# A change to a kernel

A Trainium2 kernel in raw Bass. Each change is traced through the code before it is run; then its result is given, and at the end why.

## The inputs

From the reference program:

~~~python
kernel_name = 'mk_gnn_preln_d2_gnn_r8_861c34'
~~~

The reference program's inputs, by name, type and shape:

~~~text
x: float32 [6250, 128]
src: int32 [206250]
dst: int32 [206250]
edge_attr_64: float32 [206250, 64]
L0_gnn_W: float32 [128, 128]
L1_gnn_W1: float32 [320, 256]
L1_gnn_b1: float32 [256]
L1_gnn_W2: float32 [256, 128]
L1_gnn_b2: float32 [128]
L1_gnn_U1: float32 [256, 256]
L1_gnn_b3: float32 [256]
L1_gnn_U2: float32 [256, 128]
L1_gnn_b4: float32 [128]
L1_gnn_gamma: float32 [128]
L1_gnn_beta: float32 [128]
~~~

## The kernel

This version passes the check below. Parts that the changes do not touch are left out, as marked.

~~~python
from contextlib import ExitStack
import concourse.bass as bass
import numpy as np
from concourse import mybir
F32 = mybir.dt.float32
F32R = mybir.dt.float32r
BF16 = mybir.dt.bfloat16
I32 = mybir.dt.int32
I16 = mybir.dt.int16
ALU = mybir.AluOpType
ACT = mybir.ActivationFunctionType
AX = mybir.AxisListType
P = 128
N = 6250
E = 206250
D = 128
# ... lines 17 to 19 left out
BLOCKS = -(-N // P)
NPAD = BLOCKS * P
TW = 2
# ... lines 23 to 25 left out
U = 8
HALF = U // 2
REAL = TILES + BLOCKS - 1
ITERS = -(-REAL // U)
CHUNKS = -(-ITERS * U // P)
SPAD = CHUNKS * P
SLOTS = U * TW
# ... lines 33 to 38 left out
UB = 4
UNITS = -(-BLOCKS // UB)
LAST = BLOCKS - (UNITS - 1) * UB
# ... lines 42 to 54 left out
def gnn_program(nc, x, step_src_dst, dst_rows, row_last, tile_last, ef_t, W, W1, b1, W2, b2, U1, b3,
# ... lines 56 to 63 left out
    ctx = ExitStack()
    def sem(name):
        return ctx.enter_context(nc.semaphore(name))
    def place(stack, name, shape, dt):
        return stack.enter_context(nc.sbuf_tensor(name, shape, dt))
    def blocks_table(engine, row, first, count, most):
        _, values = nc.values_load_multi_w_load_instructions(
            row[0:1, bass.ds(first, count)], engines=[engine.engine], min_val=0, max_val=most,
            skip_runtime_bounds_check_because="clamped where it is written")
        return values
    with ctx:
        ident = place(ctx, "ident", [P, P], F32)
        iota_n = place(ctx, "iota_n", [P, P], F32)
        iota_p = place(ctx, "iota_p", [P, 1], F32)
        step_rows = place(ctx, "step_rows", [P, SPAD], I32)
        c_row, t_row = step_rows[0:1, :], step_rows[32:33, :]
        idx16 = place(ctx, "idx16", [P, SPAD, TW], I16)
        relc = place(ctx, "relc", [P, SPAD, TW], BF16)
        idx_cur = place(ctx, "idx_cur", [P, SLOTS], I32)
        dis = place(ctx, "dis", [P, BLOCKS], F32)
        degree = place(ctx, "degree", [P, 2, BLOCKS], F32)
        mean = place(ctx, "mean", [P, BLOCKS], F32)
        rstd = place(ctx, "rstd", [P, BLOCKS], F32)
        eps_t = place(ctx, "eps_t", [P, 1], F32)
        power = place(ctx, "power", [P, UB], F32)
        b3_col = place(ctx, "b3_col", [P, 2], F32)
        b2_col = place(ctx, "b2_col", [P, 1], F32)
        gam_bc = place(ctx, "gam_bc", [P, D], F32)
        with ExitStack() as area:
# ... lines 93 to 110 left out
            last_i = place(area, "last_i", [P, TILES], I32)
            lastf = place(area, "lastf", [P, SPAD], F32)
            iota_s = place(area, "iota_s", [P, SPAD], F32)
            stair = place(area, "stair", [P, SPAD], BF16)
            ones = place(area, "ones", [P, P], BF16)
            small = place(area, "small", [P, 8], F32)
            step_col = place(area, "step_col", [P, CHUNKS], F32)
            c_col = place(area, "c_col", [P, CHUNKS], F32)
            t_col = place(area, "t_col", [P, CHUNKS], F32)
            t_idx = place(area, "t_idx", [P, CHUNKS], I32)
            step_i = place(area, "step_i", [P, CHUNKS, 2, TILE], I32)
            srcf = place(area, "srcf", [P, CHUNKS, TILE], F32)
        with ExitStack() as area:
            w2_sb = place(area, "w2_sb", [P, 2, D], F32)
            u1_sb = place(area, "u1_sb", [P, 2, H], F32)
            u2_sb = place(area, "u2_sb", [P, 2, D], F32)
            deg_in = [place(area, f"deg_in{i}", [P, 2, UB * P], F32) for i in range(2)]
# ... lines 128 to 134 stand in the diff
            zsq = place(area, "zsq", [P, UB, D], F32)
            zn = [place(area, f"zn{i}", [P, UB, D], F32) for i in range(2)]
            out_sb = [place(area, f"out_sb{i}", [P, UB, D], F32) for i in range(2)]
            zmean = place(area, "zmean", [P, BLOCKS], F32)
            zvar = place(area, "zvar", [P, BLOCKS], F32)
            zrstd = place(area, "zrstd", [P, BLOCKS], F32)
        bhl = place(ctx, "bhl", [P, BLOCKS, 2, H], F32R)
        with ExitStack() as area:
            xh = place(area, "xh", [P, BLOCKS, D], F32)
            sum0 = place(area, "sum0", [P, BLOCKS, D], F32)
        sum1 = place(ctx, "sum1", [P, BLOCKS, 2, P], F32)
        with ExitStack() as area:
            relf = place(area, "relf", [P, CHUNKS, TILE], F32)
            relb_rows = place(area, "relb_rows", [P, CHUNKS, TILE], BF16)
        with ExitStack() as area:
            onehot_0 = [place(area, f"onehot_0{i}", [P, HALF * TW, P], F32) for i in range(2)]
            g0 = place(area, "g0", [P, SLOTS, D], F32)
        with ExitStack() as area:
            w_sb = place(area, "w_sb", [P, D], F32)
            w1ab = place(area, "w1ab", [P, 2, H], F32)
            b1_bc = place(area, "b1_bc", [P, H], F32)
            b4_bc = place(area, "b4_bc", [P, D], F32)
            beta_bc = place(area, "beta_bc", [P, D], F32)
            h2 = [place(area, f"h2{i}", [P, UB, D], F32) for i in range(2)]
            h2b = [place(area, f"h2b{i}", [P, UB, D], F32) for i in range(2)]
            h2t = [place(area, f"h2t{i}", [P, UB, P], F32) for i in range(2)]
            t0 = [place(area, f"t0{i}", [P, UB, D], F32) for i in range(2)]
            t0t = place(area, "t0t", [P, UB, P], F32)
            t1 = [place(area, f"t1{i}", [P, UB, D], F32) for i in range(2)]
            a_out = [place(area, f"a_out{i}", [P, UB, H], F32) for i in range(2)]
            squared = place(area, "squared", [P, UB, D], F32)
        with ExitStack() as area:
# ... lines 167 to 175 left out
        bank = [ctx.enter_context(nc.psum_tensor(f"bank{i}", [P, 512], F32)) for i in range(8)]
        def width(n):
            return UB if n < UNITS - 1 else LAST
        def of(n):
            return slice(n * UB, n * UB + width(n))
        def nodes(n):
            return slice(n * UB * P, (n * UB + width(n)) * P)
        def pair_of(ap, blocks):
            return ap[:, 0:(blocks.stop - blocks.start) * H].rearrange("p (b h) -> p b h", h=H)
        def setup():
# ... lines 186 to 196 left out
            x_stats, x_mean, x_var, x_std, x_rstd, x_norm = (
                sem("x_" + k) for k in ("stats", "mean", "var", "std", "rstd", "norm"))
# ... lines 199 to 206 left out
            def group(g):
                return slice(g * GB, (g + 1) * GB)
            with nc.Block() as block:
                @block.sync
                def _(sp):
                    sp.dma_start(last_c[:], row_last).then_inc(row_last_in, 16)
                    sp.dma_start(last_i[:], tile_last.to_broadcast([P, TILES])).then_inc(tile_last_in, 16)
                    for g in range(GROUPS):
                        sp.dma_start(xh[:, group(g)], x[g * GB * P:(g + 1) * GB * P, :].rearrange("(b p) f -> p b f", p=P)).then_inc(x_in[g], 16)
                    sp.wait_ge(relf_ready, 2)
                    sp.dma_start(rel_dram.rearrange("(k p) e -> p k e", p=P), relb_rows[:]).then_inc(rel_stored, 16)
                    for g in range(GROUPS):
                        sp.wait_ge(y_ready, g + 1)
                        sp.dma_start(y_dram[g * GB * P:(g + 1) * GB * P, :].rearrange("(b p) f -> p b f", p=P),
                                     sum0[:, group(g), :]).then_inc(y_stored, 16)
# ... lines 222 to 227 left out
                def _(pool):
# ... lines 229 to 234 left out
                    def row_gathers(g):
                        for b in range(g * GB, (g + 1) * GB):
                            nc.gpsimd.indirect_dma_start(row_dst[:, b, :], None, dst_rows, bass.IndirectOffsetOnAxis(
# ... lines 238 to 241 left out
                    for k in range(CHUNKS):
                        nc.gpsimd.indirect_dma_start(flat(step_i[:, k]), None, step_src_dst, bass.IndirectOffsetOnAxis(
# ... lines 244 to 247 left out
                def _(act):
                    for b in range(BLOCKS):
                        if b % GB == 0:
                            act.wait_ge(x_in[b // GB], 16)
                        last = nc.scalar.activation(sum0[:, b, :], xh[:, b, :], ACT.Copy, accum_out=mean[:, b:b + 1])
                    last.then_inc(x_stats, 1)
                    act.wait_ge(x_mean, 1)
                    for b in range(BLOCKS):
                        last = nc.scalar.activation(sum0[:, b, :], xh[:, b, :], ACT.Square, bias=mean[:, b:b + 1],
# ... lines 257 to 259 left out
                    nc.scalar.activation(rstd[:], rstd[:], ACT.Sqrt, bias=eps_t[:], scale=1.0 / D).then_inc(x_std, 1)
# ... lines 261 to 268 left out
                    for b in range(BLOCKS):
                        last = nc.scalar.activation(sum0[:, b, :], xh[:, b, :], ACT.Relu, bias=mean[:, b:b + 1],
# ... lines 271 to 278 left out
                def _(dve):
# ... lines 280 to 297 left out
                    link(nc.vector.tensor_scalar(small[:, 0:1], iota_p[:], float(P), float(P), ALU.mult, ALU.add))
                    link(nc.vector.tensor_scalar(lastf[:, 0:TILES], lastf[:, 0:TILES], small[:, 0:1], None, ALU.is_lt))
                    link(nc.vector.tensor_reduce(small[:, 1:2], lastf[:, 0:TILES], AX.X, ALU.add))
                    link(nc.vector.tensor_tensor(small[:, 2:3], small[:, 1:2], iota_p[:], ALU.add))
                    dve.wait_ge(iotas, 5)
                    nc.vector.tensor_scalar(stair[:], iota_s[:], small[:, 2:3], None, ALU.is_gt).then_inc(stair_ready, 1)
                    dve.wait_ge(below_sum, 1)
                    nc.vector.tensor_copy(row_idx[:], bank[5][:, 0:BLOCKS]).then_inc(row_known, 1)
                    nc.vector.tensor_copy(rowf[:], bank[5][:, 0:BLOCKS])
                    dve.wait_ge(stair_sums, row_banks + 1)
                    link(nc.vector.tensor_scalar(c_col[:], bank[4][:, 0:CHUNKS], float(BLOCKS - 1), None, ALU.min))
                    link(nc.vector.tensor_tensor(t_col[:], step_col[:], c_col[:], ALU.subtract))
                    link(nc.vector.tensor_scalar(t_idx[:], t_col[:], float(TILES - 1), None, ALU.min))
                    link(nc.vector.tensor_scalar(c_col[:], c_col[:], -float(P), None, ALU.mult))
                    link(nc.vector.tensor_scalar(t_col[:], t_col[:], float(TILES - 1), -4.0 * NPAD, ALU.is_gt, ALU.mult))
                    link(nc.vector.tensor_tensor(c_col[:], c_col[:], t_col[:], ALU.add))
                    dve.sem_inc(steps_known, 1)
                    nc.vector.tensor_scalar(shift[:], iota_n[:], 1.0, iota_p[:], ALU.add, ALU.is_equal)
                    nc.vector.tensor_scalar(wrap[:], iota_n[:], float(1 - P), iota_p[:], ALU.add, ALU.is_equal).then_inc(constants, 1)
                    for k in range(row_banks):
                        w = min(512, SPAD - 512 * k)
                        at = slice(512 * k, 512 * k + w)
# ... lines 320 to 325 stand in the diff
                    dve.wait_ge(relf_ready, 1)
                    nc.vector.tensor_copy(relb_rows[:], relf[:]).then_inc(relf_ready, 1)
                    def search(g):
# ... lines 329 to 336 stand in the diff
                    link(nc.vector.reciprocal(rstd[:], rstd[:]))
                    nc.vector.tensor_tensor(mean[:], mean[:], rstd[:], ALU.mult).then_inc(x_rstd, 1)
                    for g in range(GROUPS - 4, GROUPS - 1):
                        search(g)
                    dve.wait_ge(x_norm, 1)
                    nc.vector.tensor_tensor(xh[:], xh[:], sum0[:], ALU.add)
                    search(GROUPS - 1)
                    dve.wait_ge(searched, GROUPS)
                    nc.vector.scalar_tensor_tensor(first[:, 0:BLOCKS], rowf[:], float(P), inrow[:], ALU.mult, ALU.add).then_inc(first_ready, 1)
                    dve.wait_ge(next_ready, 1)
                    link(nc.vector.tensor_tensor(count[:], bank[6][:, 0:BLOCKS], first[:, 0:BLOCKS], ALU.subtract))
                    nc.vector.tensor_scalar(dis[:], count[:], 1.0, 1.0, ALU.add, ALU.max).then_inc(deg_ready, 1)
                    link(nc.vector.tensor_scalar(degree[:, 0], count[:], 1.0, None, ALU.max))
                    link(nc.vector.reciprocal(degree[:, 0], degree[:, 0]))
                    nc.vector.tensor_scalar(degree[:, 1], count[:], 1.0, None, ALU.min).then_inc(degree_ready, 1)
                    dve.wait_ge(deg_root, 1)
                    link(nc.vector.reciprocal(dis[:], dis[:]))
                    for g in range(GROUPS):
                        nc.vector.tensor_tensor(sum0[:, group(g)], sum0[:, group(g)], per_block(dis[:, group(g)], D), ALU.mult).then_inc(y_ready, 1)
# ... lines 356 to 386 left out
        def layer0():
# ... lines 388 to 391 left out
            with nc.Block() as block:
# ... lines 393 to 396 left out
                def _(act):
                    for h in range(2):
                        indices(h, h * HALF, idx_ready)
                    with act.Fori(0, ITERS - 1) as i:
                        for h in range(2):
                            act.wait_ge(scattered, U * i + (U + (h + 1) * HALF))
                            indices(h, U * i + (U + h * HALF), idx_ready)
                @block.vector
                def _(dve):
                    dve.sem_inc(accumulated, RING)
                    def body(i, last):
                        for h in range(2):
                            if not (last and h == 1):
                                onehots(onehot_0[1 - h], U * i + (h + 1) * HALF, onehot_ready)
                            c = blocks_table(dve, c_row, U * i + h * HALF, HALF, BLOCKS - 1)
                            for j in range(HALF):
                                u = h * HALF + j
                                dve.wait_ge(scattered, U * i + (U + u + 1))
                                dve.wait_ge(accumulated, U * i + (RING + u))
                                blk = sum0[:, bass.ds(c[j], 1), :]
                                nc.vector.tensor_tensor(blk, blk, bank[u % RING][:, 0:D].unsqueeze(1),
                                                        ALU.add).then_inc(accumulated, 1)
# ... lines 419 to 423 left out
                def _(pe):
                    pe.sem_inc(scattered, U)
                    with pe.Fori(0, ITERS) as i:
                        for u in range(U):
                            if u % HALF == 0:
                                pe.wait_ge(onehot_ready, 2 * i + (u // HALF + 1))
                            pe.wait_ge(accumulated, U * i + (u + 1))
# ... lines 431 to 435 left out
        def gathers(pool, g, table, idx_ready, scattered, begun):
            with pool.Fori(0, ITERS) as i:
                for u in range(U):
                    if u % HALF == 0:
                        pool.wait_ge(idx_ready, 2 * i + (u // HALF + 1))
                    pool.wait_ge(scattered, U * i + (u + 1))
                    pool.sem_inc(begun, 1)
                    for w in range(TW):
                        j = TW * u + w
                        nc.gpsimd.indirect_dma_start(
                            g[:, j, :], None, table,
                            bass.IndirectOffsetOnAxis(ap=idx_cur[:, j:j + 1], axis=0)).then_inc(gathered[j], 16)
        def indices(h, step, idx_ready):
            at = slice(h * HALF * TW, (h + 1) * HALF * TW)
            nc.scalar.copy(idx_cur[:, at], flat(idx16[:, bass.ds(step, HALF), :])).then_inc(idx_ready, 1)
        def onehots(to, step, ready):
            rel = flat(relc[:, bass.ds(step, HALF), :])
            nc.vector.tensor_tensor(to[:], per_block(rel, P), per_column(iota_n[:], HALF * TW), ALU.is_equal).then_inc(ready, 1)
        def middle():
            weights = sem("mid_weights")
            (scaled, turned, turned_out, multiplied, tanhed, x1_ready, mean_ready, squares_ready, var_ready, rstd_ready,
             shift_ready, normed, x1b_ready, h2b_ready, h2_turned, h2t_ready) = (
                sem("mid_" + k) for k in ("scaled", "turned", "turned_out", "multiplied", "tanhed", "x1_ready", "mean_ready",
                                          "squares_ready", "var_ready", "rstd_ready", "shift_ready", "normed", "x1b_ready",
# ... lines 460 to 464 left out
            def pairs(n):
                return [(2 * n + q, slice(2 * q, min(2 * q + 2, width(n)))) for q in range(-(-width(n) // 2))]
# ... lines 467 to 472 left out
            def pipeline(*stages):
                for i in range(-1, UNITS + 3):
                    for stage, lag in stages:
                        if 0 <= i - lag < UNITS:
                            stage(i - lag)
            with nc.Block() as block:
                @block.sync
                def _(sp):
# ... lines 481 to 485 left out
                    def store_rows(n):
                        b = n % 2
                        sp.wait_ge(x1b_ready, n + 1)
                        sp.dma_start(x1_dram[:, nodes(n)], flat(xh[:, of(n)])).then_inc(x1_stored, 16)
# ... lines 490 to 497 left out
                    pipeline((store_rows, 2), (store_a, 3), (store_h2t, 2))
# ... lines 499 to 504 left out
                def _(pool):
                    def scale(n):
                        if n >= 2:
                            pool.wait_ge(turned, n - 1)
                        nc.gpsimd.tensor_tensor(t0[n % 2][:, 0:width(n)], sum0[:, of(n)], per_block(dis[:, of(n)], D),
                                                ALU.mult).then_inc(scaled, 1)
                    def residuals(n):
                        pool.wait_ge(normed, n + 1)
                        pool.wait_ge(weights, 80)
                        nc.gpsimd.tensor_tensor(xh[:, of(n)], xh[:, of(n)], per_column(beta_bc[:], width(n)), ALU.add).then_inc(x1b_ready, 1)
                        if n >= 2:
                            pool.wait_ge(h2b_stored[n % 2], stores(n - 2))
                        nc.gpsimd.tensor_tensor(h2b[n % 2][:, 0:width(n)], h2[n % 2][:, 0:width(n)],
                                                per_column(b4_bc[:], width(n)), ALU.add).then_inc(h2b_ready, 1)
                    def invert(n):
                        pool.wait_ge(var_ready, n + 1)
                        nc.gpsimd.tensor_tensor(rstd[:, of(n)], rstd[:, of(n)], power[:, 0:width(n)], ALU.pow).then_inc(rstd_ready, 1)
                        pool.wait_ge(rstd_ready, n + 1)
                        nc.gpsimd.tensor_tensor(mean[:, of(n)], mean[:, of(n)], rstd[:, of(n)], ALU.mult).then_inc(shift_ready, 1)
                    pipeline((scale, -1), (residuals, 2), (invert, 1))
                @block.scalar
                def _(act):
# ... lines 527 to 536 left out
                    def squares(n):
                        act.wait_ge(mean_ready, n + 1)
                        if n >= 1:
                            act.wait_ge(squares_ready, n)
                        for k in range(width(n)):
                            b = n * UB + k
                            last = nc.scalar.activation(squared[:, k, :], xh[:, b, :], ACT.Square, bias=mean[:, b:b + 1],
                                                        accum_out=rstd[:, b:b + 1])
                        last.then_inc(squares_ready, 1)
                    def split_b(n):
                        for m, blocks in pairs(n):
                            act.wait_ge(b_made, m + 1)
                            nc.scalar.copy(bhl[:, n * UB + blocks.start:n * UB + blocks.stop, 0, :], pair_of(b_bank(m), blocks)).then_inc(b_high, 1)
# ... lines 550 to 555 left out
                    def norm(n):
                        act.wait_ge(shift_ready, n + 1)
                        if n >= 2:
                            act.wait_ge(h2_turned, n - 1)
                            act.wait_ge(h2b_ready, n - 1)
                        for k in range(width(n)):
                            b = n * UB + k
                            last = nc.scalar.activation(h2[n % 2][:, k, :], xh[:, b, :], ACT.Relu, bias=mean[:, b:b + 1],
                                                        scale=rstd[:, b:b + 1])
                        last.then_inc(normed, 1)
                    pipeline((tanh, 1), (turn_out, 0), (squares, 1), (split_b, 3), (turn_h2_out, 2), (norm, 1))
                @block.vector
                def _(dve):
                    link = Chain(dve, dve_done)
                    def residual(n):
                        dve.wait_ge(tanhed, n + 1)
                        nc.vector.tensor_tensor(xh[:, of(n)], xh[:, of(n)], t1[n % 2][:, 0:width(n)], ALU.add).then_inc(x1_ready, 1)
# ... lines 573 to 578 stand in the diff
                            if n >= 2:
                                dve.wait_ge(a_stored[n % 2], stores(n - 2))
                            nc.vector.tensor_tensor(a_out[n % 2][:, blocks], pair_of(a_bank(m), blocks),
                                                    per_column(b1_bc[:], blocks.stop - blocks.start), ALU.add).then_inc(a_ready, 1)
                    def variance(n):
                        dve.wait_ge(squares_ready, n + 1)
                        nc.vector.tensor_scalar(rstd[:, of(n)], rstd[:, of(n)], 1.0 / D, EPS, ALU.mult, ALU.add).then_inc(var_ready, 1)
                    def b_rest(n):
                        for m, blocks in pairs(n):
                            at = slice(n * UB + blocks.start, n * UB + blocks.stop)
                            dve.wait_ge(b_high, m + 1)
# ... lines 590 to 596 stand in the diff
                    def turn(source, to, n, done):
                        for k in range(width(n)):
                            last = nc.tensor.transpose(bank[to][:, k * P:(k + 1) * P], source[n % 2][:, k, :], ident[:])
                        last.then_inc(done, 1)
                    def turn_sums(n):
                        pe.wait_ge(scaled, n + 1)
                        if n >= 1:
                            pe.wait_ge(turned_out, n)
                        turn(t0, 0, n, turned)
                    def by_w1(n):
                        pe.wait_ge(h2t_ready, n + 1)
                        for m, blocks in pairs(n):
                            for part, (to, made) in enumerate(((a_bank(m), a_made), (b_bank(m), b_made))):
                                if part == 0 and m >= 2:
                                    pe.wait_ge(a_ready, m - 1)
                                if part == 1 and m >= 3:
                                    pe.wait_ge(b_low, m - 2)
# ... lines 614 to 631 left out
                    pipeline((turn_sums, 0), (by_w1, 3), (turn_h2, 2), (by_w, 0))
        def layer1():
# ... lines 634 to 646 left out
            w1c_in, w1c_high, w1c_ready, zeroed = sem("l1_w1c_in"), sem("l1_w1c_high"), sem("l1_w1c_ready"), sem("l1_zeroed")
            pre_bank, sum_bank = bank[0:RING], bank[RING:2 * RING]
            low = slice(ED, P)
            with nc.Block() as block:
                @block.sync
                def _(sp):
                    rel_flat = rel_dram.rearrange("(o s) e -> o (s e)", o=1)
                    def load(h, step):
                        sp.dma_start(relb[h][:].rearrange("p s e -> p (s e)"),
                                     rel_flat[:, bass.ds(step * TILE, HALF * TILE)].to_broadcast([P, HALF * TILE])).then_inc(rel_loaded[h], 16)
                        t = blocks_table(sp, t_row, step, HALF, TILES - 1)
                        for j in range(HALF):
                            for part in (slice(0, ED), low):
                                sp.dma_start(ef[h][part, j, :], ef_t[bass.ds(t[j], 1)].rearrange("o k e -> (o k) e")).then_inc(ef_loaded[h], 16)
                    for part in (slice(0, ED), low):
# ... lines 662 to 665 left out
                    sp.dma_start(b2_col[:], b2).then_inc(update_weights, 16)
                    sp.dma_start(gam_bc[:], gamma.to_broadcast([P, D])).then_inc(update_weights, 16)
                    with sp.Fori(0, ITERS - 1) as i:
                        for h in range(2):
                            sp.wait_ge(ef_split, 2 * i + (h + 1))
                            load(h, U * i + (U + h * HALF))
# ... lines 672 to 676 left out
                def _(act):
# ... lines 678 to 686 left out
                    def body(i, last):
                        for u in range(U):
                            act.wait_ge(added, U * i + (RING + u + 1))
                            nc.scalar.activation(g1[:, TW * u:TW * u + TW, :], g1[:, TW * u:TW * u + TW, :], ACT.Gelu).then_inc(gelued, 1)
                            if u % HALF == HALF - 1 and not last:
                                indices(u // HALF, U * i + (U + u + 1 - HALF), idx_ready)
                                round_ef(u // HALF, i + 2)
                    with act.Fori(0, ITERS - 1) as i:
                        body(i, False)
                    body(ITERS - 1, True)
                @block.vector
                def _(dve):
                    dve.sem_inc(added, RING)
                    dve.sem_inc(accumulated, RING)
                    def onehots_t(h, loads):
                        dve.wait_ge(rel_loaded[h], 16 * loads)
                        nc.vector.tensor_scalar(onehot_t[h][:], relb[h][:], iota_p[:], None, ALU.is_equal).then_inc(onehot_t_ready, 1)
                    def split_ef(h, halves):
                        dve.wait_ge(ef_high, halves)
                        nc.vector.tensor_tensor(ef_hl[h][low], ef[h][low], ef_hl[h][low], ALU.subtract).then_inc(ef_split, 1)
                    def add(i, u):
                        s = TW * (u % U)
                        for j in range(s, s + TW):
                            dve.wait_ge(gathered[j], 16 * i + (before + 16 * (u // U + 1)))
                        dve.wait_ge(pre_ready, U * i + (u + 1))
# ... lines 712 to 725 stand in the diff
                                if more and j == 0:
                                    onehots_t(1 - h, i + (1 + h))
# ... lines 728 to 742 stand in the diff
                @block.tensor
                def _(pe):
                    pe.sem_inc(scattered, U)
                    pe.wait_ge(w1c_ready, 1)
                    def pre(i, u, c):
                        pe.wait_ge(added, U * i + (u + 1))
                        if u % HALF == 0:
                            pe.wait_ge(onehot_t_ready, 2 * i + (u // HALF + 1))
                            pe.wait_ge(ef_split, 2 * i + (u // HALF + 1))
                        h = (u // HALF) % 2
                        for w in range(TW):
                            to = pre_bank[u % RING][:, w * H:(w + 1) * H]
                            feats = ef_hl[h][:, u % HALF, w * P:(w + 1) * P]
                            hot = onehot_t[h][:, TW * (u % HALF) + w, :]
                            for part in range(2):
                                nc.tensor.matmul(to, feats, w1c_hl[:, part, :], start=part == 0, stop=False)
                            for part in range(2):
                                last = nc.tensor.matmul(to, hot, bhl[:, bass.ds(c, 1), part, :].rearrange("p o h -> p (o h)"),
                                                        start=False, stop=part == 1)
                        last.then_inc(pre_ready, 1)
                    def scatter(i, u):
                        pe.wait_ge(gelued, U * i + (u + 1))
                        if u % HALF == 0:
                            pe.wait_ge(onehot_ready, 2 * i + (u // HALF + 1))
                        pe.wait_ge(accumulated, U * i + (u + 1))
                        for a in range(2):
                            for w in range(TW):
                                last = nc.tensor.matmul(sum_bank[u % RING][:, a * P:(a + 1) * P],
                                                        g1[:, TW * u + w, a * P:(a + 1) * P],
                                                        onehot_1[u // HALF][:, TW * (u % HALF) + w, :], start=w == 0, stop=w == TW - 1)
                        last.then_inc(scattered, 1)
                    def body(i, last):
                        for u in range(U):
                            if u % HALF == 0:
                                c = blocks_table(pe, c_row, U * i + (u + LAG), HALF, BLOCKS - 1)
                            scatter(i, u)
                            if not (last and u + LAG >= U):
                                pre(i, u + LAG, c[u % HALF])
                    c = blocks_table(pe, c_row, 0, LAG, BLOCKS - 1)
                    for u in range(LAG):
                        pre(0, u, c[u])
                    with pe.Fori(0, ITERS - 1) as i:
                        body(i, False)
# ... lines 786 to 794 stand in the diff
                [sem(f"up_{k}{i}") for i in range(2)] for k in ("deg_loaded", "h2t_loaded", "h2b_loaded", "x1_loaded", "stored"))
            def transfers(n):
                return 16 * (n // 2 + 1)
            def pipeline(*stages):
                for i in range(-3, UNITS + 3):
                    for stage, lag in stages:
                        if 0 <= i - lag < UNITS:
                            stage(i - lag)
            with nc.Block() as block:
                @block.sync
                def _(sp):
                    sp.dma_start(w2_sb[:], W2.rearrange("(a f) h -> f a h", a=2)).then_inc(weights, 16)
                    sp.dma_start(u1_sb[:], U1.rearrange("(a f) h -> f a h", a=2)).then_inc(weights, 16)
                    sp.dma_start(u2_sb[:], U2.rearrange("(a f) h -> f a h", a=2)).then_inc(weights, 16)
                    def load_degrees(n):
                        if n >= 2:
                            sp.wait_ge(agg_ready, n - 1)
                        sp.dma_start(deg_in[n % 2][:, :, 0:width(n) * P],
                                     degree_dram[:, nodes(n)].rearrange("(o k) n -> o k n", o=1).to_broadcast([P, 2, width(n) * P])).then_inc(deg_loaded[n % 2], 16)
                    def load_h2t(n):
                        if n >= 2:
                            sp.wait_ge(hid_ready, 2 * (n - 1))
                        sp.dma_start(h2t_in[n % 2][:, 0:width(n) * P], h2t_dram[:, nodes(n)]).then_inc(h2t_loaded[n % 2], 16)
                    def load_rows(n):
                        if n >= 2:
                            sp.wait_ge(z_ready, n - 1)
                        sp.dma_start(flat(h2b_in[n % 2][:, 0:width(n)]), h2b_dram[:, nodes(n)]).then_inc(h2b_loaded[n % 2], 16)
                        if n >= 2:
                            sp.wait_ge(out_ready, n - 1)
                        sp.dma_start(flat(x1_in[n % 2][:, 0:width(n)]), x1_dram[:, nodes(n)]).then_inc(x1_loaded[n % 2], 16)
                    def store(n):
                        sp.wait_ge(out_ready, n + 1)
                        full = min(width(n), N // P - n * UB)
                        if full:
                            first = n * UB * P
                            sp.dma_start(out[first:first + full * P, :].rearrange("(b p) f -> p b f", p=P),
                                         out_sb[n % 2][:, 0:full, :]).then_inc(stored[n % 2], 16)
                        if full < width(n):
                            rows = N - N // P * P
                            sp.dma_start(out[N - rows:N, :], out_sb[n % 2][0:rows, full, :]).then_inc(stored[n % 2], 16)
                    assert LAST == 1
                    pipeline((load_degrees, -2), (load_h2t, -2), (load_rows, -1), (store, 2))
                    for n in (UNITS - 2, UNITS - 1):
# ... lines 838 to 849 stand in the diff
                        pool.wait_ge(rstd_ready, n + 1)
                        nc.gpsimd.tensor_tensor(zmean[:, of(n)], zmean[:, of(n)], zrstd[:, of(n)], ALU.mult).then_inc(shift_ready, 1)
                    def finish(n):
                        pool.wait_ge(gained, n + 1)
                        pool.wait_ge(x1_loaded[n % 2], transfers(n))
                        if n >= 2:
# ... lines 856 to 862 stand in the diff
                    def aggregate(n):
                        at = slice(0, width(n) * P)
                        if n >= 2:
                            dve.wait_ge(hid_ready, 2 * (n - 1))
                        dve.wait_ge(deg_loaded[n % 2], transfers(n))
# ... lines 868 to 875 stand in the diff
                        dve.wait_ge(h2b_loaded[n % 2], transfers(n))
                        if n >= 2:
                            dve.wait_ge(normed, n - 1)
                        nc.vector.tensor_tensor(flat(zz[n % 2][:, 0:w]), bank[6 + n % 2][:, 0:w * D], flat(h2b_in[n % 2][:, 0:w]),
                                                ALU.add).then_inc(z_ready, 1)
                        dve.wait_ge(z_ready, n + 1)
                        link(nc.vector.tensor_reduce(zmean[:, of(n)], zz[n % 2][:, 0:w], AX.X, ALU.add))
                        nc.vector.tensor_scalar(zmean[:, of(n)], zmean[:, of(n)], -1.0 / D, None, ALU.mult).then_inc(zmean_ready, 1)
                    def variance(n):
                        dve.wait_ge(squares_ready, n + 1)
                        nc.vector.tensor_scalar(zvar[:, of(n)], zvar[:, of(n)], 1.0 / D, EPS, ALU.mult, ALU.add).then_inc(var_ready, 1)
                    def gain(n):
# ... lines 888 to 894 stand in the diff
                        w = width(n)
                        if n >= 2:
                            act.wait_ge(upd_ready, n - 1)
                        for a in range(2):
                            act.wait_ge(hid_ready, 2 * n + a + 1)
                            last = nc.scalar.activation(flat(hidt[n % 2][:, a, 0:w]), bank[2 + 2 * a + n % 2][:, 0:w * P], ACT.Gelu, bias=b3_col[:, a:a + 1])
                        last.then_inc(hid_out, 1)
                    def squares(n):
                        act.wait_ge(zmean_ready, n + 1)
                        if n >= 1:
                            act.wait_ge(squares_ready, n)
                        for k in range(width(n)):
                            b = n * UB + k
                            last = nc.scalar.activation(zsq[:, k, :], zz[n % 2][:, k, :], ACT.Square, bias=zmean[:, b:b + 1],
                                                        accum_out=zvar[:, b:b + 1])
                        last.then_inc(squares_ready, 1)
                    def norm(n):
                        act.wait_ge(shift_ready, n + 1)
                        if n >= 2:
                            act.wait_ge(out_ready, n - 1)
                        for k in range(width(n)):
                            b = n * UB + k
# ... lines 917 to 923 stand in the diff
                        if n >= 2:
                            pe.wait_ge(agg_ready, n - 1)
                        for a in range(2):
                            last = nc.tensor.matmul(bank[n % 2][:, 0:width(n) * P], w2_sb[:, a, :], sum1[:, of(n), a, :], start=a == 0, stop=a == 1)
                        last.then_inc(agg_made, 1)
                    def by_u1(n):
                        pe.wait_ge(h2t_loaded[n % 2], transfers(n))
                        if n >= 2:
                            pe.wait_ge(hid_out, n - 1)
                        at = slice(0, width(n) * P)
                        for a in range(2):
                            to = bank[2 + 2 * a + n % 2][:, at]
                            nc.tensor.matmul(to, u1_sb[:, 0, a * P:(a + 1) * P], h2t_in[n % 2][:, at], start=True, stop=False)
                            if a == 0:
                                pe.wait_ge(agg_ready, n + 1)
                            nc.tensor.matmul(to, u1_sb[:, 1, a * P:(a + 1) * P], aggt[n % 2][:, at], start=False, stop=True).then_inc(hid_ready, 1)
                    def by_u2(n):
                        pe.wait_ge(hid_out, n + 1)
                        if n >= 2:
                            pe.wait_ge(z_ready, n - 1)
# ... lines 944 to 946 left out
                        last.then_inc(upd_ready, 1)
                    pe.wait_ge(weights, 48)
                    pipeline((by_w2, -1), (by_u2, 1), (by_u1, 0))
# ... lines 950 to 997 left out
~~~

## The check

Each version is built for the chip and then run in the instruction-level simulator with its race detector on. The run must end, and the outputs must be finite and agree with the reference within bounds. A version can fail by a data race, a semaphore race, a deadlock, NaN or inf, wrong values, a read of memory that it has not written, or a refusal by the build. The simulator fills memory that was never written with NaN and refuses most reads of bytes that still belong to an earlier tile.

## Change 1, to the kernel above

~~~diff
--- before.py
+++ after.py
@@ -128,7 +128,6 @@
             h2b_in = [place(area, f"h2b_in{i}", [P, UB, D], F32) for i in range(2)]
             h2t_in = [place(area, f"h2t_in{i}", [P, UB * P], F32) for i in range(2)]
             x1_in = [place(area, f"x1_in{i}", [P, UB, D], F32) for i in range(2)]
-            bias2 = [place(area, f"bias2{i}", [P, UB * P], F32) for i in range(2)]
             aggt = [place(area, f"aggt{i}", [P, UB * P], F32) for i in range(2)]
             hidt = [place(area, f"hidt{i}", [P, 2, UB, P], F32) for i in range(2)]
             zz = [place(area, f"zz{i}", [P, UB, D], F32) for i in range(2)]
@@ -320,6 +319,8 @@
                         link(nc.vector.tensor_scalar(c_row[:, at], bank[k][0:1, 0:w], float(BLOCKS - 1), None, ALU.min))
                         link(nc.vector.tensor_tensor(lastf[32:33, 0:w], iota_s[32:33, at], bank[k][32:33, 0:w], ALU.subtract))
                         link(nc.vector.tensor_scalar(t_row[:, at], lastf[32:33, 0:w], float(TILES - 1), 0.0, ALU.min, ALU.max))
+                    dve.wait_ge(x_stats, 1)
+                    nc.vector.tensor_scalar(mean[:], mean[:], -1.0 / D, None, ALU.mult).then_inc(x_mean, 1)
                     dve.wait_ge(steps_in, 16 * CHUNKS)
                     nc.vector.tensor_copy(srcf[:], step_i[:, :, 0, :]).then_inc(srcf_ready, 1)
                     nc.vector.tensor_tensor(relf[:], step_i[:, :, 1, :], per_block(c_col[:], TILE), ALU.add).then_inc(relf_ready, 1)
@@ -329,8 +330,6 @@
                         dve.wait_ge(row_dst_in[g], 16 * GB)
                         link(nc.vector.tensor_tensor(before[:, group(g)], row_dst[:, group(g)], per_block(node[:, group(g)], P), ALU.is_lt))
                         nc.vector.tensor_reduce(inrow[:, group(g)], before[:, group(g)], AX.X, ALU.add).then_inc(searched, 1)
-                    dve.wait_ge(x_stats, 1)
-                    nc.vector.tensor_scalar(mean[:], mean[:], -1.0 / D, None, ALU.mult).then_inc(x_mean, 1)
                     for g in range(GROUPS - 4):
                         search(g)
                     dve.wait_ge(x_std, 1)
@@ -573,6 +572,9 @@
                         dve.wait_ge(x1_ready, n + 1)
                         link(nc.vector.tensor_reduce(mean[:, of(n)], xh[:, of(n)], AX.X, ALU.add))
                         nc.vector.tensor_scalar(mean[:, of(n)], mean[:, of(n)], -1.0 / D, None, ALU.mult).then_inc(mean_ready, 1)
+                    def zero(n):
+                        dve.wait_ge(scaled, n + 1)
+                        nc.vector.memset(sum0[:, of(n)], 0.0)
                     def take_a(n, which):
                         for m, blocks in pairs(n)[which]:
                             dve.wait_ge(a_made, m + 1)
@@ -590,7 +592,7 @@
                             nc.vector.tensor_tensor(bhl[:, at, 1, :], pair_of(b_bank(m), blocks), bhl[:, at, 0, :],
                                                     ALU.subtract).then_inc(b_low, 1)
                     dve.wait_ge(weights, 80)
-                    pipeline((residual, 1), (lambda n: take_a(n, slice(0, 1)), 3), (variance, 1),
+                    pipeline((zero, 0), (residual, 1), (lambda n: take_a(n, slice(0, 1)), 3), (variance, 1),
                              (lambda n: take_a(n, slice(1, 2)), 3), (b_rest, 3))
                 @block.tensor
                 def _(pe):
@@ -712,14 +714,14 @@
                         g = flat(g1[:, s:s + TW, :])
                         nc.vector.tensor_tensor(g, g, pre_bank[u % RING][:], ALU.add).then_inc(added, 1)
                     def body(i, last):
+                        c = blocks_table(dve, c_row, U * i, U, BLOCKS - 1)
                         for h in range(2):
                             more = not (last and h == 1)
-                            c = blocks_table(dve, c_row, U * i + h * HALF, HALF, BLOCKS - 1)
                             for j in range(HALF):
                                 u = h * HALF + j
                                 dve.wait_ge(scattered, U * i + (U + u + 1))
                                 dve.wait_ge(accumulated, U * i + (RING + u))
-                                blk = sum1[:, bass.ds(c[j], 1)].rearrange("p o a n -> p o (a n)")
+                                blk = sum1[:, bass.ds(c[u], 1)].rearrange("p o a n -> p o (a n)")
                                 nc.vector.tensor_tensor(blk, blk, sum_bank[u % RING][:, 0:H].unsqueeze(1), ALU.add).then_inc(accumulated, 1)
                                 if not (last and u + LAG >= U):
                                     add(i, u + LAG)
@@ -728,15 +730,15 @@
                                     split_ef(1 - h, 2 * i + (h + 2))
                                 if more and j == 1:
                                     onehots(onehot_1[1 - h], U * i + (h + 1) * HALF, onehot_ready)
+                    nc.vector.memset(xh[:], 0.0).then_inc(zeroed, 1)
+                    dve.wait_ge(zeroed, 1)
                     dve.wait_ge(w1c_high, 1)
                     nc.vector.tensor_tensor(w1c_hl[:, 1, :], w1c[:], w1c_hl[:, 0, :], ALU.subtract).then_inc(w1c_ready, 1)
                     onehots_t(0, 1)
                     split_ef(0, 1)
                     onehots(onehot_1[0], 0, onehot_ready)
-                    nc.vector.memset(sum1[:], 0.0).then_inc(zeroed, 1)
                     for u in range(LAG):
                         add(0, u)
-                    dve.wait_ge(zeroed, 1)
                     with dve.Fori(0, ITERS - 1) as i:
                         body(i, False)
                     body(ITERS - 1, True)
@@ -786,9 +788,9 @@
                     body(ITERS - 1, True)
         def update():
             weights = sem("up_weights")
-            (means, bias_ready, agg_made, agg_ready, hid_ready, hid_out, upd_ready, z_ready, zmean_ready, squares_ready, var_ready,
+            (means, agg_made, agg_ready, hid_ready, hid_out, upd_ready, z_ready, zmean_ready, squares_ready, var_ready,
              rstd_ready, shift_ready, normed, gained, out_ready, dve_done) = (
-                sem("up_" + k) for k in ("means", "bias_ready", "agg_made", "agg_ready", "hid_ready", "hid_out", "upd_ready", "z_ready",
+                sem("up_" + k) for k in ("means", "agg_made", "agg_ready", "hid_ready", "hid_out", "upd_ready", "z_ready",
                                          "zmean_ready", "squares_ready", "var_ready", "rstd_ready", "shift_ready", "normed",
                                          "gained", "out_ready", "dve_done"))
             deg_loaded, h2t_loaded, h2b_loaded, x1_loaded, stored = (
@@ -838,12 +840,6 @@
                         sp.wait_ge(stored[n % 2], transfers(n))
                 @block.gpsimd
                 def _(pool):
-                    def bias(n):
-                        pool.wait_ge(deg_loaded[n % 2], transfers(n))
-                        if n >= 2:
-                            pool.wait_ge(agg_ready, n - 1)
-                        at = slice(0, width(n) * P)
-                        nc.gpsimd.tensor_scalar(bias2[n % 2][:, at], deg_in[n % 2][:, 1, at], b2_col[:], None, ALU.mult).then_inc(bias_ready, 1)
                     def invert(n):
                         pool.wait_ge(var_ready, n + 1)
                         nc.gpsimd.tensor_tensor(zrstd[:, of(n)], zvar[:, of(n)], power[:, 0:width(n)], ALU.pow).then_inc(rstd_ready, 1)
@@ -856,7 +852,7 @@
                             pool.wait_ge(stored[n % 2], transfers(n - 2))
                         nc.gpsimd.tensor_tensor(out_sb[n % 2][:, 0:width(n)], zn[n % 2][:, 0:width(n)], x1_in[n % 2][:, 0:width(n)],
                                                 ALU.add).then_inc(out_ready, 1)
-                    pipeline((bias, -1), (invert, 1), (finish, 1))
+                    pipeline((finish, 2), (invert, 1))
                 @block.vector
                 def _(dve):
                     link = Chain(dve, dve_done)
@@ -868,8 +864,8 @@
                         dve.wait_ge(agg_made, n + 1)
                         nc.vector.tensor_tensor(aggt[n % 2][:, at], bank[n % 2][:, at], deg_in[n % 2][:, 0, at], ALU.mult).then_inc(means, 1)
                         dve.wait_ge(means, n + 1)
-                        dve.wait_ge(bias_ready, n + 1)
-                        nc.vector.tensor_tensor(aggt[n % 2][:, at], aggt[n % 2][:, at], bias2[n % 2][:, at], ALU.add).then_inc(agg_ready, 1)
+                        nc.vector.scalar_tensor_tensor(aggt[n % 2][:, at], deg_in[n % 2][:, 1, at], b2_col[:], aggt[n % 2][:, at],
+                                                       ALU.mult, ALU.add).then_inc(agg_ready, 1)
                     def residual(n):
                         w = width(n)
                         dve.wait_ge(upd_ready, n + 1)
@@ -888,7 +884,7 @@
                         dve.wait_ge(normed, n + 1)
                         zs = zn[n % 2][:, 0:width(n)]
                         nc.vector.tensor_tensor(zs, zs, per_column(gam_bc[:], width(n)), ALU.mult).then_inc(gained, 1)
-                    pipeline((residual, 1), (variance, 1), (aggregate, -1), (gain, 1))
+                    pipeline((aggregate, -1), (gain, 2), (residual, 1), (variance, 1))
                 @block.scalar
                 def _(act):
                     def gelu(n):
@@ -917,7 +913,7 @@
                             last = nc.scalar.activation(zn[n % 2][:, k, :], zz[n % 2][:, k, :], ACT.Identity, bias=zmean[:, b:b + 1],
                                                         scale=zrstd[:, b:b + 1])
                         last.then_inc(normed, 1)
-                    pipeline((squares, 1), (norm, 1), (gelu, 0))
+                    pipeline((squares, 1), (gelu, 0), (norm, 1))
                 @block.tensor
                 def _(pe):
                     def by_w2(n):
~~~

### Trace

1. Hunks, in order.
 - Allocation: `bias2` (2 x 2048 B per partition) goes; `aggt`, `hidt`, `zz` and later tiles of that area slide down.
 - Setup, DVE: the `x_stats` wait and the `mean` scaling (`x_mean`) move ahead of the `steps_in` wait.
 - Middle, DVE: new `zero(n)` waits `scaled` and memsets `sum0[:, of(n)]`; it enters the pipeline at lag 0.
 - Layer 1, DVE: one `blocks_table` of U=8 replaces two of 4; index `c[u]`.
 - Layer 1, DVE: `memset(sum1[:])` becomes `memset(xh[:])`, moved first, with the `zeroed` wait directly after.
 - Update: semaphore `bias_ready` and Pool's `bias` go; a `scalar_tensor_tensor` does the bias on DVE; pipelines on Pool, DVE and Act are reordered, with `finish` and `gain` at lag 2.

2. Is `sum1` still fully zero before it is accumulated? `xh` and `sum0` are placed in an area that closes directly before `sum1 = place(ctx, ...)`, so `sum1` takes their bytes. BLOCKS = ceil(6250/128) = 49. `xh` is 49*128*4 = 25088 B, `sum0` the same, and `sum1` is 49*2*128*4 = 50176 B. 25088 is a multiple of 32, and the two halves add up exactly. `xh` zeroed in layer 1 plus `sum0` zeroed in the middle covers all of `sum1`.

3. Does `zero` cover all of `sum0`, and only after its last reader? UNITS = 13, LAST = 1; units 0..11 cover blocks 0..47 and unit 12 covers block 48. The printed reader is Pool's `scale(n)`, which reads `sum0[:, of(n)]` and increments `scaled`; `zero(n)` waits `scaled >= n + 1`. An increment on the Pool `tensor_tensor` itself comes on completion by all eight cores, so the read is over. PE's `turn_sums` reads `t0`, not `sum0`. `t0`, `h2` and the other tiles of the middle are placed above `sum1`, so they do not touch these bytes. Some bodies of the middle are left out; no printed line reads or writes `sum0` later.

4. The memset of `sum0` carries no increment. What orders it with layer 1's read-modify-write of `sum1`? The two are in different Blocks. `scale` already depends on Block ends: it reads DVE's layer-0 writes on Pool with no wait on `accumulated`. Within layer 1, DVE also waits for `zeroed`, `w1c_high`, `gathered` and `scattered` before the first accumulation. The Block boundary closes this.

5. Can `zero` make the middle pipeline cyclic? At DVE trip i=n it needs `scale(n)`, on Pool trip n-1 as first stage. For n=0 this is Pool trip -1, with no wait. For n=5 it waits `turned >= 4`, made by `turn_sums(3)` on PE trip 3; earlier Pool work is `residuals(1)` and `invert(2)` on trip 3, fed by Act and DVE trips up to 3. DVE at trip 5 has passed those. For n=12 the same distances hold. No cycle.

6. Does the early `memset(xh[:])` race with the middle? Accesses of `xh` there are Act's `norm`, Pool's `residuals`, and SP's store to `x1_dram` with `x1_stored`. The engine accesses end with the Block. The lines following SP's pipeline, where the `x1_stored` wait would be, are left out, so they cannot be judged; the old memset already overwrote the same bytes in layer 1. Within layer 1, `zeroed` reaches 1 and is waited before any accumulate, and no printed reader needs old `xh`.

7. `blocks_table(dve, c_row, U * i, U, ...)`: trip 0 reads columns 0..7, a middle trip 50 reads 400..407, and the last ends at ITERS*U, which is at most SPAD by the definition of CHUNKS. `c[u]` for u=4..7 equals the former second load's `c[j]`. Eight registers per body replace four plus four; the total loaded is unchanged, though the liveness is longer. The Trainium skill does not say how many registers an engine has.

8. Setup: could DVE stall at `x_stats`? Act's first work is the stats loop, waiting only for `x_in`; SP issues those DMAs before waiting `relf_ready`. Nothing in that path needs `srcf` or `relf`. `mean` is read after its last accumulator write, since `last.then_inc(x_stats, 1)` is on a strict FIFO engine. Releasing Act sooner is harmless: it already wrote `sum0` in the first pass.

9. Update bias: the call computes `deg_in[1] * b2_col + aggt`, the old bias sum, in the argument order of setup's `scalar_tensor_tensor`. All operands are SBUF F32 and start at partition 0, so no quadrant mismatch. Same-engine RAW on `aggt` is closed by `dve.wait_ge(means, n + 1)`. The removed waits on `deg_loaded` are replaced by the one already in `aggregate`. SP reloads `deg_in` after `agg_ready >= n - 1`, which now follows both reads. Names and strings in the tuple are 16 and 16, in the same order.

10. Update deadlock: the tightest wait is `load_rows(i+1)` on SP trip i, needing `out_ready >= i`, thus `finish(i-1)`, now on Pool trip i+1. That needs `gain(i-1)` on DVE trip i+1, behind `aggregate(i+2)`. This needs `deg_loaded` for i+2, issued on SP trip i before `load_rows`, and `by_w2(i+2)`, first on PE trip i+1. PE trip i needs `h2t` of i (SP trip i-2). `gain(i-1)` needs `norm(i-1)` on Act trip i, fed by `gelu(i)`'s input from `by_u1(i)` and by `invert(i-1)` on Pool trip i. Pool trip i first does `finish(i-2)`, needing `gain(i-2)`, DVE trip i, and so `norm(i-2)`, Act trip i-1. With i=1: `load_rows(2)` waits `finish(0)`, which needs `gain(0)`, behind `aggregate(3)`, which uses `deg_in` of unit 3, already issued. None needs the rows of i+1.

11. Tail: `finish(12)` and `gain(12)` run at trip 14, inside range(-3, 16). SP `store(12)` is on trip 14 too and waits `out_ready` 13. DVE within one trip: `residual(i-1)` then `variance(i-1)` waits `squares(i-1)`, first on Act trip i; Act trip i-1 ends with `norm(i-2)`, fed by Pool trip i-1. No cycle.

12. Reused buffers after reordering: `zn` is rewritten after `out_ready >= n - 1`; `zz` after `normed >= n - 1`; `aggt` after `hid_ready >= 2(n-1)`; banks 6 and 7 after `z_ready >= n - 1`; banks 0 and 1 after `agg_ready >= n - 1`. Counts, not program position, protect them.

13. Weighing: no fault found. The riskiest new access is `memset(sum0[:, of(n)])`, whose bytes later serve as half of `sum1`; `dve.wait_ge(scaled, n + 1)` closes it against the reader, and the exact overlay of `sum1` on `xh` plus `sum0` closes the coverage. The remaining risk is in unseen lines and registers. The forecast is that the version passes.

Verdict before the run: it passes the check (chance of passing: 90 in 100).

### Result

The version read memory that it had not written, or went out of bounds.

~~~text
RuntimeError: Attempt to read data for sbuf tensor sum1 (id: 80) accessed memory that's potentially conflicting with
  - xh (line 68, 
~~~

## Trying a fix

The message, cut after `xh (line 68, `, says that a read of `sum1` met bytes that still belong to `xh`. Layer 1's first such read is `nc.vector.tensor_tensor(blk, blk, ...)`. The change set it off by replacing `memset(sum1[:])` with `memset(xh[:])`: the addresses are right, but zeros written under `xh` do not make the bytes `sum1`'s. `zero(n)` makes the same slip under `sum0`. Both zeroings must therefore be written through `sum1`. Seen as rows of 512 B, `sum1` has 98 rows: rows 0 to 48 are `xh`'s 25088 B, and rows 49 to 97 are `sum0`'s, so `sum0` block b is row `BLOCKS + b`. Naming those rows keeps the split between the middle and layer 1; one memset of all of `sum1` would leave `zero` useless.

~~~diff
--- before.py
+++ after.py
@@ -575,5 +575,6 @@
                     def zero(n):
                         dve.wait_ge(scaled, n + 1)
-                        nc.vector.memset(sum0[:, of(n)], 0.0)
+                        first = BLOCKS + n * UB
+                        nc.vector.memset(sum1[:].rearrange("p b a n -> p (b a) n")[:, first:first + width(n)], 0.0)
                     def take_a(n, which):
                         for m, blocks in pairs(n)[which]:
@@ -731,5 +732,5 @@
                                 if more and j == 1:
                                     onehots(onehot_1[1 - h], U * i + (h + 1) * HALF, onehot_ready)
-                    nc.vector.memset(xh[:], 0.0).then_inc(zeroed, 1)
+                    nc.vector.memset(sum1[:].rearrange("p b a n -> p (b a) n")[:, 0:BLOCKS], 0.0).then_inc(zeroed, 1)
                     dve.wait_ge(zeroed, 1)
                     dve.wait_ge(w1c_high, 1)
~~~

Every byte of `sum1` is now last written through `sum1`: unit 12 ends at row 49 + 49 = 98, and the layer 1 memset covers rows 0 to 48, so block 24 takes one row from each. Addresses, waits and counts stay the same. The risks are a check coarser than bytes, which would refuse later reads of `sum0` or `xh` in the middle, a left-out reader, or a hidden fault in the reordered update. These are moderate. Chance of passing: 77 in 100.

The patched version passed the check.

The run confirms that writing the zeros under `sum1` ends the refusal, and that reads of `sum0` and `xh` in the middle are not refused; it was not run on a chip. The same addresses receive the same zeros at the same points, so the patch only quiets the check, and gives up no part of the change. "must" is too strong: one `memset(sum1[:])` in layer 1 would also pass ownership on. The run tested both hunks together.

## Why change 1 failed

The rule that decides the case comes from the check: it refuses most reads of bytes that still belong to an earlier tile, whatever values they hold. Before the change, `nc.vector.memset(sum1[:], 0.0)` wrote the whole tensor under its own name ahead of the first accumulation. By the printed code a chip would find zeros at those addresses with or without the repair, so only the checker objects; not run on a chip.

The trace in hindsight. Step 2 went wrong, and step 13 rested on it. Step 2 counted bytes: "`xh` zeroed in layer 1 plus `sum0` zeroed in the middle covers all of `sum1`". The addresses are right, but it took for granted that a write under one tensor's name makes the bytes readable under another's. Asking who writes `sum1` as `sum1` before the first accumulation would have shown the fault.

Step 6 noted that "the old memset already overwrote the same bytes" but missed that it also passed them to `sum1`. Its list of the accesses of `xh` in the middle is also incomplete: Act's `squares` reads it, and DVE's `residual` and the `tensor_reduce` into `mean` access it. That is harmless here, since those accesses end with the Block too. Step 13 even named the overlay as what closes the coverage, when writing the zeros across it under `xh` and `sum0` was the fault. The runs named no second fault. The patched version keeps the waits and the reordered pipelines and passes, which agrees with steps 5, 10 and 11 finding no deadlock.

To carry over. When an initialising write moves from a tensor to older tensors that overlay the same bytes, check that every byte read under the new tensor's name is still written under that name first, or that all names are views of one tensor.
